# A change to a kernel

A Trainium2 kernel in raw Bass. Each change is traced through the code before it is run; then its result is given, and at the end why.

## The inputs

From the reference program:

~~~python
kernel_name = 'mk_lm_tower_d1_tok_ids768_r4_644d17'
~~~

The reference program's inputs, by name, type and shape:

~~~text
x: int32 [32, 256]
L0_tok_embedding: float32 [8000, 192]
L0_tok_pos_enc: float32 [256, 192]
L0_tok_ln_g: float32 [4, 192]
L0_tok_ln_b: float32 [4, 192]
L0_tok_Win: float32 [4, 384, 192]
L0_tok_b_in: float32 [4, 384]
L0_tok_convw: float32 [4, 192, 4]
L0_tok_convb: float32 [4, 192]
L0_tok_Wd: float32 [4, 192, 192]
L0_tok_bd: float32 [4, 192]
L0_tok_WB: float32 [4, 192, 192]
L0_tok_bB: float32 [4, 192]
L0_tok_WC: float32 [4, 192, 192]
L0_tok_bC: float32 [4, 192]
L0_tok_Wout: float32 [4, 192, 192]
L0_tok_bout: float32 [4, 192]
L0_attn_wq: float32 [192, 192]
L0_attn_bq: float32 [192]
L0_attn_wk: float32 [192, 192]
L0_attn_bk: float32 [192]
L0_attn_wv: float32 [192, 192]
L0_attn_bv: float32 [192]
L0_attn_wo: float32 [192, 192]
L0_attn_bo: float32 [192]
L0_ffn_weight_t: int8 [192, 192]
L0_ffn_bias: float32 [192]
~~~

## The kernel

This version passes the check below. Parts that the changes do not touch are left out, as marked.

~~~python
from contextlib import ExitStack
import numpy as np
import concourse.bass as bass
from concourse import mybir
F32 = mybir.dt.float32
I32 = mybir.dt.int32
U32 = mybir.dt.uint32
BF16 = mybir.dt.bfloat16
ALU = mybir.AluOpType
ACT = mybir.ActivationFunctionType
AX = mybir.AxisListType.X
P = 128
D = 192
HI, LO = 128, 64
S = 256
# ... lines 16 to 19 left out
Z_H, Z_LC, B_PAD, B_H, C_H, Z_COLS = 0, 128, 256, 448, 576, 704
B_LOW = (B_PAD + 64, B_PAD)
# ... lines 22 to 30 left out
def wait(eng, sem, value):
    if isinstance(value, int) and value <= 0:
        return
    eng.wait_ge(sem, value)
def build(nc, tokens, embedding, pos_enc, w_uv_d, w_z_d, w_o_d, gain_d, vec_d, bout, w_qkv_d, b_qkv_d, w_out_d,
          b_out_d, w_ffn_d, b_ffn_d, rope_d, out):
    L = w_uv_d.shape[1]
# ... lines 38 to 42 left out
    with ExitStack() as ctx:
# ... lines 44 to 47 left out
        def sem(name):
            return ctx.enter_context(nc.semaphore(name))
# ... lines 50 to 82 left out
        sums = sa("sums", [P, 2, UV_COLS])
# ... lines 84 to 88 left out
        w_z = sa("w_z", [P, 2, 2, Z_COLS], F32R)
        w_z_rest = sa("w_z_rest", [P, 2, 2, Z_COLS], F32R)
        ucr_h = sa("ucr_h", [P, 2, 2 * S], F32R)
        ucr_l = sa("ucr_l", [P, 2, 2 * S], F32R)
        ucr_r = sa("ucr_r", [P, 2, 2 * S], F32R)
# ... lines 94 to 110 left out
        cb_l = sa("cb_l", [P, 2, S])
        hc_h = sa("hc_h", [P, 2 * S])
        hc_l = sa("hc_l", [P, S])
        ysb = sa("ysb", [P, 2, CT])
        layers_memory.close()
        rows_memory.close()
        xs1 = sb("xs1", [P, 2, 2, 2 * D], F32R)
        h1_t = sb("h1_t", [P, 2, 3, P], F32R)
        st2 = sb("st2", [P, 4, 6])
        mv2 = sb("mv2", [P, 4, 2])
        lnt2 = sb("lnt2", [P, 3, 4])
        rstd2 = sb("rstd2", [P, 4])
        mx = sb("mx", [P, 2, 2, H])
        o_sum = sb("o_sum", [P, 2, H])
        qk_rows = sb("qk_rows", [P, 2, 2, 2 * D])
        parts = sb("parts", [P, 2, 2, 2, H, HS], F32R)
        v_rows = sb("v_rows", [P, 2, 2, D])
        v_aug = sb("v_aug", [P, 2, 2, H, 2 * DH])
        rot = sb("rot", [P, 2, 2 * H, 2, R])
        mx_t = sb("mx_t", [H, 2, S], F32R)
        q_t = sb("q_t", [P, 2, H // 2, S], F32R)
        k_t = sb("k_t", [P, 2, H // 2, S], F32R)
        probs = sb("probs", [P, 2, 2, 4 * S])
        o_t = sb("o_t", [P, 3 * S])
        o_rows = sb("o_rows", [P, 2, D])
        or_t = sb("or_t", [P, 2 * S])
        xn2 = sb("xn2", [P, 2, D])
        xq = sb("xq", [P, 2, D], BF16)
        xq_t = sb("xq_t", [P, 2 * S], BF16)
        y_out = sb("y_out", [P, 2, 2, D])
        banks = [ps(f"banks{i}") for i in range(4)]
        (B_UH, B_ZH, B_BH, B_BL, B_VH, B_UVL, B_ZCL, B_CH) = [banks[i // 2][:, i % 2, :] for i in range(8)]
        B_T = (B_BH, B_BL, B_CH)
        B_O = (B_UH, B_ZH)
        s_w = sem("s_w")
        s_tok = sem("s_tok")
        s_ident = sem("s_ident")
        s_identr = sem("s_identr")
        s_ones = sem("s_ones")
        s_pad = sem("s_pad")
        s_zero = sem("s_zero")
        s_nbd = sem("s_nbd")
        s_tokstep = sem("s_tokstep")
        s_tokT = sem("s_tokT")
        s_idx = sem("s_idx")
        s_idx4 = sem("s_idx4")
        s_emb = [sem(f"s_emb{k}") for k in range(FIRST)]
        s_pos = sem("s_pos")
        s_wo = sem("s_wo")
        s_layer = [sem(f"s_layer{l}") for l in range(L)]
        gain_spread = sem("gain_spread")
        sums_step = sem("sums_step")
        sums_ready = sem("sums_ready")
        means_done = sem("means_done")
        w_centred = sem("w_centred")
        w_biased = sem("w_biased")
        w_rounded = sem("w_rounded")
        w_split = sem("w_split")
        mean_spread = sem("mean_spread")
        qkv_means = sem("qkv_means")
        qkv_centred = sem("qkv_centred")
        qkv_rounded = sem("qkv_rounded")
        qkv_split = sem("qkv_split")
        x_loaded = sem("x_loaded")
        stats_done = sem("stats_done")
        var_ready = sem("var_ready")
        ln_step = sem("ln_step")
        rstd_ready = sem("rstd_ready")
        xs_rounded = sem("xs_rounded")
        xs_ready = sem("xs_ready")
        t_done = sem("t_done")
        ht_ready = sem("ht_ready")
        uh_done = sem("uh_done")
        ul_done = sem("ul_done")
        uv_done = sem("uv_done")
        u_saved = sem("u_saved")
        tap_first_h = sem("tap_first_h")
        tap_first_l = sem("tap_first_l")
        taps = sem("taps")
        uc_rounded = sem("uc_rounded")
        uc_ready = sem("uc_ready")
        sv_l_ready = sem("sv_l_ready")
        sv_ready = sem("sv_ready")
        zh_done = sem("zh_done")
        z_done = sem("z_done")
        dh_ready = sem("dh_ready")
        decay_ready = sem("decay_ready")
        b_done = sem("b_done")
        c_done = sem("c_done")
        inp_step = sem("inp_step")
        scan_step = sem("scan_step")
        hc_step = sem("hc_step")
        o_done = sem("o_done")
        y_copied = sem("y_copied")
        x_biased = sem("x_biased")
        x_updated = sem("x_updated")
        s_out = [sem(f"s_out{k}") for k in range(2)]
        s_w2 = sem("s_w2")
        s_const = sem("s_const")
        s_identb = sem("s_identb")
        mt_placed = [sem(f"mt_placed{k}") for k in range(2)]
        names = """stats2_done var2_ready ln2_step rstd2_ready xs1_rounded xn1_ready t1_done h1_ready qk_done qk_saved roped hi_ready parts_ready v_done v_saved
            v_placed tr_done tr_saved s_done max_done mt_done mt_saved st_done exp_done av_done
            ot_saved or_done o_step o_ready ott_done ott_saved wo_done x1_biased x1_ready xn2_ready
            q_step xq_ready xt_done xt_saved ff_done x2_biased y_ready""".split()
        (stats2_done, var2_ready, ln2_step, rstd2_ready, xs1_rounded, xn1_ready, t1_done, h1_ready, qk_done, qk_saved, roped, hi_ready, parts_ready, v_done, v_saved,
         v_placed, tr_done, tr_saved, s_done, max_done, mt_done, mt_saved, st_done, exp_done, av_done,
         ot_saved, or_done, o_step, o_ready, ott_done, ott_saved, wo_done, x1_biased, x1_ready, xn2_ready,
         q_step, xq_ready, xt_done, xt_saved, ff_done, x2_biased, y_ready) = [sem(name) for name in names]
        def half(b):
            return slice(b * LO, (b + 1) * LO)
        def tile_of(c, k):
            return bass.ds((c * CT + k) * D, D)
        def steps(eng, step):
            LEAD = 6
            for l in range(L):
                for k in range(LEAD):
                    m = l * NCH + k
                    step(lambda lag, m=m: item(m - lag), l, k)
                last = NCH - (4 if l == 0 else 2)
                with eng.Fori(0, (last - LEAD) // 2) as j:
                    for s in range(2):
                        base = LEAD + s
                        step(lambda lag, l=l, base=base, j=j: (
                            l * NCH + base - lag + 2 * j, l, base - lag + 2 * j, (base - lag) % 2), l, None)
                for m in range(l * NCH + last, (l + 1) * NCH):
                    step(lambda lag, m=m: item(m - lag), l, m - l * NCH)
            for m in range(ITEMS, ITEMS + 3):
                step(lambda lag, m=m: item(m - lag), L, m - ITEMS)
        def item(n):
            return (n, n // NCH, n % NCH, n % 2) if 0 <= n < ITEMS else None
        def first_of_layer(it):
            return isinstance(it[0], int) and it[2] == 0
        def ahead(n, k):
            return min(n + k, ITEMS) if isinstance(n, int) else n + k
        PREP_SUMS, PREP_MEANS, PREP_CENTRE, PREP_ROUND, PREP_SPLIT = 2, 3, 4, 5, 5
        PREP_LATER = 10
        QKV_MEANS, QKV_CENTRE, QKV_ROUND, QKV_SPLIT = (3, 4), (4, 5), 14, 15
        QKV_COLS = ((0, 2 * D), (2 * D, 3 * D))
        def prepared(l, k, place):
            return l + 1 if k == place + (PREP_LATER if l == 0 else 0) and l + 1 < L else None
        SEQ = NT // 2
        LEAD2 = 10
        EARLY = 2
        def steps2(eng, step):
            for m in range(EARLY, LEAD2):
                step(lambda lag, m=m: m if lag is None else seq(m - lag))
            with eng.Fori(0, (SEQ - LEAD2) // 2) as j:
                for s in range(2):
                    step(lambda lag, s=s, j=j: LEAD2 + s + 2 * j if lag is None else (
                        LEAD2 + s - lag + 2 * j, (LEAD2 + s - lag) % 2))
            for m in range(SEQ, SEQ + 7):
                step(lambda lag, m=m: m if lag is None else seq(m - lag))
        def seq(n):
            return (n, n % 2) if 0 <= n < SEQ else None
        def rows_of(n, k):
            return bass.ds((2 * n + k) * D, D)
        B_W, B_S, B_ST, B_OT, B_OT2 = (B_VH, B_UVL), (B_BH, B_BL), (B_UH, B_ZH), B_ZCL, B_CH
        B_SS, B_SST = banks[1][:], banks[0][:]
        B_H1, B_H2, B_MT, B_QK, B_OR, B_V, B_OTT, B_FF, B_WO = (
            B_W[1], B_W[0], B_W[0], (B_W[0], B_W[1]), (B_W[1], B_W[0]), B_W[0], B_W[1], B_W[1], B_W[1])
        B_HEADS = [B_W[k] for k in (0, 1, 0, 1, 0, 0)]
        B_XT = B_OT2[:, S:2 * S]
        block = ctx.enter_context(nc.Block())
        @block.sync
        def _(sp):
# ... lines 277 to 291 left out
            for k, (lo, hi) in enumerate(((0, P), (P, D))):
# ... lines 293 to 322 left out
        def _(pool):
# ... lines 324 to 343 left out
            for n in range(FIRST):
                wait(pool, s_idx4, n + 1)
                gather(n, n, n % 2)
                if n == 1:
                    for k, value in enumerate((EPS, -0.5, 1.5)):
# ... lines 349 to 358 left out
            def split_weights(l):
# ... lines 360 to 364 left out
                for k in range(2):
                    nc.gpsimd.tensor_tensor(w_z_rest[:, s, k, :], raw_z[:, k, :], w_z[:, s, k, :].bitcast(F32),
# ... lines 367 to 496 left out
                    add_rows(0, b_out, x1_biased)
                    inverse_deviation2(1)
                    rounded_there(1, seq(1))
                    round_rows2(seq(1))
                    attention_constants()
                elif l == L and k == 2:
                    for t in range(2):
                        rotate(seq(0), t)
                    for t in range(2):
                        pool.wait_ge(hi_ready, t + 1)
                        low_parts(0, t)
                    pool.wait_ge(xn1_ready, 2)
                    add_rows(1, b_out, x1_biased)
            steps(pool, step)
            def step2(at):
                inverse_deviation2(at(None))
                rounded_there(at(None), at(0))
                if at(1) is not None:
                    rotate(at(1), 0)
                round_rows2(at(0))
                it = at(3)
                if it is not None:
                    n, s = it
                    wait(pool, v_saved, n + 1)
                    wait(pool, av_done, 3 * (n - 1))
                    nc.gpsimd.tensor_tensor(
                        v_aug[:, s, :, :, 0:DH], v_rows[:, s].rearrange("p k (h d) -> p k h d", d=DH),
                        b_qkv[:, 2 * D:3 * D].rearrange("p (h d) -> p h d", d=DH)[:, None].broadcast_to([P, 2, H, DH]),
                        ALU.add).then_inc(v_placed, 1)
                it = at(1)
                if it is not None:
                    n, s = it
                    rotate(it, 1)
                    for t in range(2):
                        wait(pool, hi_ready, 2 * n + t + 1)
                        if t == 1 and at(0) is not None:
                            wait(pool, xn1_ready, at(0)[0] + 1)
                        low_parts(s, t)
                it = at(0)
                if it is not None:
                    n, s = it
                    if at(1) is None:
                        wait(pool, xn1_ready, n + 1)
                    add_rows(n, b_out, x1_biased)
                it = at(6)
                if it is not None:
                    n, s = it
                    wait(pool, xn2_ready, n + 1)
                    add_rows(n, b_ffn, x2_biased)
            steps2(pool, step2)
        @block.tensor
        def _(pe):
            pe.wait_ge(s_ident, 2)
            pe.wait_ge(s_tokstep, 4)
            nc.tensor.transpose(B_ZH[:, 0:NT], tok_n[:], ident[0:NT, 0:NT]).then_inc(s_tokT, 1)
            pe.wait_ge(s_ones, 1)
            pe.wait_ge(s_identr, 1)
            def means(l):
                pe.wait_ge(s_layer[l], W_LAYER)
                pe.wait_ge(gain_spread, 2)
                nc.tensor.matmul(B_VH[:, 0:UV_COLS], gain_rows[:, 0, :], raw_uv[:, 0, :], start=True, stop=False)
                nc.tensor.matmul(B_VH[:, 0:UV_COLS], gain_rows[0:LO, 1, :], raw_uv[0:LO, 1, :], start=False, stop=True)
                for g in range(3):
                    c = slice(g * P, (g + 1) * P)
                    o = B_VH[:, UV_COLS + g:UV_COLS + g + 1]
                    nc.tensor.matmul(o, raw_uv[:, 0, c], gain[:, l, 0, 1:2], start=True, stop=False)
                    last = nc.tensor.matmul(o, raw_uv[0:LO, 1, c], gain[0:LO, l, 1, 1:2], start=False, stop=True)
                last.then_inc(means_done, 1)
            def means_of_sums(l):
                pe.wait_ge(mean_spread, 1)
                pe.wait_ge(sums_ready, 2 * l)
                nc.tensor.matmul(B_ZCL[:, 0:UV_COLS], gain_rows[:, 0, :], sums[:, 0, :], start=True, stop=True)
                for g in range(3):
                    last = nc.tensor.matmul(B_ZCL[:, UV_COLS + g:UV_COLS + g + 1], sums[:, 1, g * P:(g + 1) * P],
                                            ones[:, 0:1], start=True, stop=True)
                last.then_inc(means_done, 1)
            def uv_product(l, col, out):
                c, s = slice(col, col + HI), l % 2
                passes = ((w_uv[:, s, 0, c], ht[0]), (w_uv[:, s, 1, c], ht[1]), (w_uv[:, s, 2, c], ht[2]),
                          (w_uv_rest[:, s, 0, c], ht[0]), (w_uv_rest[:, s, 1, c], ht[1]))
# ... lines 577 to 598 stand in the diff
                n, l, c, s = it
                if first_of_layer(it):
                    pe.wait_ge(w_split, 4 * (l + 1))
                wait(pe, ht_ready, n + 1)
                wait(pe, sv_l_ready, n)
                uv_product(l, UV_L, B_UVL).then_inc(ul_done, 1)
                wait(pe, sv_ready, n)
                uv_product(l, UV_V, B_VH).then_inc(uv_done, 1)
                wait(pe, x_updated, n - 2)
                uv_product(l, UV_H, B_UH).then_inc(uh_done, 1)
            def z_c(it, centred):
                if it is None:
                    return
# ... lines 612 to 623 stand in the diff
                n, l, c, s = it
                wait(pe, xs_ready, n + 1)
                wait(pe, inp_step, 2 * (n - 2))
                for g in range(3):
                    if g == 2:
                        wait(pe, hc_step, 2 * (n - 2) - 1)
                    for k in range(CT):
                        last = nc.tensor.transpose(B_T[g][:, k * P:(k + 1) * P].bitcast(F32R),
                                                   xs[:, k, g * P:(g + 1) * P], identr[:])
                last.then_inc(t_done, 1)
            def rows(it):
                if it is None:
                    return
                n, l, c, s = it
                if first_of_layer(it) and l == 0:
                    pe.wait_ge(s_wo, 16 * (1 + L))
                wait(pe, sv_ready, n + 1)
                wait(pe, x_updated, n)
                wait(pe, tap_first_h, ahead(n, 3))
                def out(k, y):
                    return B_O[k // 2][:, 2 * D + k % 2:2 * D + k % 2 + 1] if y else (
                        B_O[k // 2][:, (k % 2) * D:(k % 2 + 1) * D])
                def high(k):
                    return slice(k * P, (k + 1) * P)
                def low(k):
                    return slice((k % 2) * P, (k % 2 + 1) * P)
                for k in range(CT):
                    if k == 2:
                        wait(pe, dh_ready, ahead(n, 2))
                    nc.tensor.matmul(out(k, False), sv_h[:, s, high(k)], w_o[:, l, 0, :], start=(k % 2 == 0), stop=False,
                                     skip_group_check=True)
                wait(pe, hc_step, 2 * (n + 1))
                for k in range(CT):
                    nc.tensor.matmul(out(k, True), hc_h[:, high(k)], ones[:, 0:1], start=False, stop=False,
                                     skip_group_check=True)
                for k in (0, 2, 1, 3):
                    nc.tensor.matmul(out(k, False), sv_l[half(k // 2), s, low(k)], w_o[half(k // 2), l, 1, :],
                                     start=False, stop=True, skip_group_check=True)
                for k in (0, 2, 1, 3):
                    last = nc.tensor.matmul(out(k, True), hc_l[half(k // 2), low(k)], ones[half(k // 2), 0:1],
                                            start=False, stop=True, skip_group_check=True)
                last.then_inc(o_done, 1)
            def b_c(it):
                if it is None:
# ... lines 668 to 676 stand in the diff
                pe.wait_ge(mean_spread, 1)
                nc.tensor.matmul(B_ZCL[:, 0:hi - lo], gain_rows[:, 0, :], raw_qkv[:, 0, lo:hi], start=True, stop=False)
                nc.tensor.matmul(B_ZCL[:, 0:hi - lo], gain_rows[0:LO, 1, :], raw_qkv[0:LO, 1, lo:hi], start=False,
                                 stop=True).then_inc(qkv_means, 1)
            means(0)
            def rows_turned(src, dst, idn):
                for k in range(2):
                    nc.tensor.transpose(dst[:, k * P:(k + 1) * P], src[:, k, 0:HI], idn)
                for k in range(2):
                    last = nc.tensor.transpose(dst[0:LO, S + k * P:S + (k + 1) * P], src[:, k, HI:D], idn)
                return last
            def both_rows_times(turned, w, cols, dst):
                for k in range(2):
                    nc.tensor.matmul(dst[:, k * D:(k + 1) * D], turned[:, k * P:(k + 1) * P], w[:, 0, cols],
                                     start=(k == 0), stop=False, skip_group_check=True)
                for k in range(2):
                    last = nc.tensor.matmul(dst[:, k * D:(k + 1) * D], turned[0:LO, S + k * P:S + (k + 1) * P],
                                            w[0:LO, 1, cols], start=False, stop=True, skip_group_check=True)
                return last
            def turn_heads(it, g):
                if it is None:
                    return
                n, s = it
                wait(pe, parts_ready, 2 * (n + 1))
                for o in range(2):
                    for t in range(2):
                        last = nc.tensor.transpose(B_HEADS[g][:, (2 * o + t) * P:(2 * o + t + 1) * P].bitcast(F32R),
                                                   parts[:, s, t, o, 2 * g:2 * g + 2, :].rearrange("p h d -> p (h d)"),
                                                   identr[:])
                last.then_inc(tr_done, 1)
            def scores(it, g):
                if it is None:
                    return
                n, s = it
                wait(pe, tr_saved, 6 * n + g + 1)
                wait(pe, max_done, 6 * n + g)
                for t in range(2):
                    for j in range(2):
                        q = slice(HS * j, HS * j + HS)
                        last = nc.tensor.matmul(B_S[j][:, t * S:(t + 1) * S], q_t[q, s, g, t * P:(t + 1) * P],
                                                k_t[q, s, g, :], start=True, stop=True)
                last.then_inc(s_done, 1)
            def scores_t(it, g):
                if it is None:
                    return
                n, s = it
                wait(pe, mt_placed[s], 16 * (n - s) + 32)
                wait(pe, exp_done, 6 * n + g)
                for t in range(2):
                    for j in range(2):
                        q = slice(HS * j, HS * j + HS)
                        last = nc.tensor.matmul(B_ST[j][:, t * S:(t + 1) * S], k_t[q, s, g, t * P:(t + 1) * P],
                                                q_t[q, s, g, :], start=True, stop=True)
                last.then_inc(st_done, 1)
            def values(it, p):
                if it is None:
                    return
                n, s = it
                wait(pe, exp_done, 6 * n + 2 * p + 2)
                wait(pe, v_placed, n + 1)
                if p == 0:
                    wait(pe, ot_saved, n)
                bank, c = ((B_OT, 0), (B_OT, S), (B_OT2, 0))[p]
                for t in range(2):
                    for h in range(4):
                        last = nc.tensor.matmul(bank[32 * h:32 * h + 32, c:c + S], v_aug[:, s, t, 4 * p + h, :],
                                                probs[:, (s + p) % 2, h // 2,
                                                      (2 * (h % 2) + t) * S:(2 * (h % 2) + t + 1) * S],
                                                start=(t == 0), stop=(t == 1), skip_group_check=True)
                last.then_inc(av_done, 1)
            def turn_max(it):
                if it is None:
                    return
                n, s = it
                wait(pe, max_done, 6 * (n + 1))
                for t in range(2):
                    last = nc.tensor.transpose(B_MT[0:H, t * P:(t + 1) * P], mx[:, s, t, :], ident[:])
                last.then_inc(mt_done, 1)
            X1_PARTS = [(t_, g_) for t_ in range(2) for g_ in range(3)]
            def turn_x1(it, second):
# ... lines 757 to 760 left out
                for k, (t_, g_) in enumerate(X1_PARTS[4:] if second else X1_PARTS[:4]):
# ... lines 762 to 764 left out
            def qkv_product(t_, cols, dst):
                passes = ((0, w_qkv[:, 0, cols]), (1, w_qkv[:, 1, cols]), (2, w_qkv[:, 2, cols]),
                          (0, w_qkv_rest[:, 0, cols]), (1, w_qkv_rest[:, 1, cols]))
                for k, (g_, w) in enumerate(passes):
                    last = nc.tensor.matmul(dst, h1_t[:, t_, g_, :], w, start=(k == 0), stop=(k == len(passes) - 1))
                return last
            def project_qk(it, t):
# ... lines 772 to 775 left out
                qkv_product(t, slice(0, 2 * D), B_QK[t][:, 0:2 * D]).then_inc(qk_done, 1)
            def project_v(it):
# ... lines 778 to 780 left out
                for t in range(2):
                    last = qkv_product(t, slice(2 * D, 3 * D), B_V[:, t * D:(t + 1) * D])
# ... lines 783 to 798 left out
            def project_o(it):
# ... lines 800 to 803 left out
                both_rows_times(or_t, w_out, slice(0, D), B_WO).then_inc(wo_done, 1)
# ... lines 805 to 810 left out
            def feed_forward(it):
# ... lines 812 to 815 left out
                both_rows_times(xq_t, w_ffn, slice(0, D), B_FF).then_inc(ff_done, 1)
# ... lines 817 to 820 left out
            def step(at, l, k):
                first = l == L and k == 2
# ... lines 823 to 827 left out
                if first:
# ... lines 829 to 833 left out
                if first:
                    project_qk(seq(0), 0)
                b_c(at(3))
                if first:
# ... lines 838 to 912 left out
        def _(act):
# ... lines 914 to 918 left out
            def round_weights(l):
                s = l % 2
                wait(act, c_done, (l - 1) * NCH)
                act.wait_ge(s_layer[l], W_LAYER)
                for k in range(2):
                    act.activation(w_z[:, s, k, :], raw_z[:, k, :], ACT.Identity).then_inc(w_rounded, 1)
# ... lines 925 to 929 left out
            def save_u(it, part):
# ... lines 931 to 933 left out
                if part:
                    wait(act, ul_done, n + 1)
                    wait(act, taps, 6 * n)
                    for b in range(2):
                        last = act.activation(u_l[half(b), 3:3 + S], B_UVL[0:LO, b * S:(b + 1) * S], ACT.Identity,
# ... lines 939 to 945 left out
            def first_tap(it, part):
# ... lines 947 to 949 left out
                if part:
                    wait(act, uc_ready, n - 1)
                    wait(act, inp_step, 2 * (n - 1))
                    for b in range(2):
                        last = act.activation(uc_l[half(b), s], B_UVL[0:LO, b * S:(b + 1) * S], ACT.Identity,
# ... lines 955 to 959 left out
            def decay(it):
# ... lines 961 to 963 left out
                wait(act, zh_done, n + 1)
                wait(act, scan_step, 2 * (n - 1))
                act.activation(dc_h[:, s], B_ZH[:].rearrange("p (b t) -> p b t", b=2), ACT.Sigmoid, scale=-1.0,
                               bias=v(l, 0, V_BD)).then_inc(dh_ready, 1)
                wait(act, z_done, n + 1)
                for b in range(2):
                    act.activation(dc_l[half(b), s], B_ZCL[0:LO, b * S:(b + 1) * S], ACT.Sigmoid, scale=-1.0,
                                   bias=v(l, 1, V_BD)[0:LO])
                wait(act, hc_step, 2 * (n - 1))
                for b in range(2):
                    last = act.activation(cb_l[half(b), s], B_ZCL[LO:P, b * S:(b + 1) * S], ACT.Identity,
# ... lines 975 to 994 left out
            def round_uc(it):
# ... lines 996 to 999 left out
                wait(act, c_done, n - 1)
                for b in range(2):
                    last = act.activation(ucr_l[half(b), s, b * S:(b + 1) * S], uc_l[half(b), s], ACT.Identity)
                last.then_inc(uc_rounded, 1)
                wait(act, taps, 6 * n + 6)
                act.activation(ucr_h[:, s, :], uc_h[:, s].rearrange("p b t -> p (b t)"), ACT.Identity
                               ).then_inc(uc_rounded, 1)
            def gates(it):
# ... lines 1008 to 1012 left out
                for b in range(2):
                    last = act.activation(sv_l[half(b), s, :], B_UVL[LO:P, b * S:(b + 1) * S], ACT.Sigmoid,
# ... lines 1015 to 1018 left out
            def turned(src, dst, t_sem, n, done):
                wait(act, t_sem, n + 1)
                act.activation(dst[:, 0:S], src[:, 0:S], ACT.Identity)
                act.activation(dst[0:LO, S:2 * S], src[0:LO, S:2 * S], ACT.Identity).then_inc(done, 1)
# ... lines 1023 to 1125 left out
        def _(dve):
# ... lines 1127 to 1138 left out
            nc.vector.tensor_copy(idx[:, 0:NT], B_ZH[:, 0:NT]).then_inc(s_idx, 1)
# ... lines 1140 to 1147 left out
            def centre_weights(l):
                dve.wait_ge(means_done, l + 1)
                bank = B_VH if l == 0 else B_ZCL
                for k in range(3):
                    nc.vector.scalar_tensor_tensor(out=raw_uv[:, k, :], in0=raw_uv[:, k, :], scalar=gain[:, l, k, 0:1],
                                                   in1=bank[:, 0:UV_COLS], op0=ALU.mult,
                                                   op1=ALU.subtract).then_inc(w_centred, 1)
                whole, low, high = slice(0, P), slice(0, LO), slice(LO, P)
                for part, which, rows, g in ((0, V_BU, whole, 0), (1, V_BU, low, 1), (1, V_BV, high, 1),
                                             (0, V_BV, whole, 2)):
                    b = v(l, part, which)[rows]
                    last = nc.vector.tensor_tensor(b, b, bank[rows, UV_COLS + g:UV_COLS + g + 1], ALU.add)
# ... lines 1160 to 1166 left out
            def split_weights():
# ... lines 1168 to 1171 left out
                for k in range(2):
                    nc.vector.tensor_tensor(w_z_rest[:, 0, k, :], raw_z[:, k, :], w_z[:, 0, k, :].bitcast(F32),
                                            ALU.subtract).then_inc(w_split, 1)
            def centre_qkv(part):
                lo, hi = QKV_COLS[part]
                dve.wait_ge(qkv_means, part + 1)
                for p in range(3):
                    nc.vector.tensor_tensor(raw_qkv[:, p, lo:hi], raw_qkv[:, p, lo:hi], B_ZCL[:, 0:hi - lo],
# ... lines 1180 to 1244 left out
            def rest_of_uc(it, part):
# ... lines 1246 to 1249 left out
                if part == 0:
                    nc.vector.tensor_tensor(ucr_r[:, s, :], uc_h[:, s].rearrange("p b t -> p (b t)"),
                                            ucr_h[:, s, :].bitcast(F32), ALU.subtract).then_inc(uc_ready, 1)
                else:
                    for b in range(2):
                        q = slice(b * S, (b + 1) * S)
                        nc.vector.tensor_tensor(ucr_l[half(1 - b), s, q], uc_l[half(b), s],
                                                ucr_l[half(b), s, q].bitcast(F32), ALU.subtract)
# ... lines 1258 to 1260 left out
            def recurrence_high(it):
# ... lines 1262 to 1264 left out
                wait(dve, b_done, n + 1)
                nc.vector.scalar_tensor_tensor(out=inp_h[:], in0=B_BH[:].rearrange("p (b t) -> p b t", b=2),
                                               scalar=v(l, 0, V_BB), in1=uc_h[:, s], op0=ALU.add,
                                               op1=ALU.mult).then_inc(inp_step, 1)
                nc.vector.scalar_tensor_tensor(out=inp_l[:], in0=B_BL[:, 0:S], scalar=v(l, 1, V_BB), in1=uc_l[:, s],
# ... lines 1270 to 1277 left out
            def recurrence_rest(it):
# ... lines 1279 to 1284 left out
                wait(dve, c_done, n + 1)
                wait(dve, o_done, n)
                wait(dve, scan_step, 2 * n + 1)
                nc.vector.scalar_tensor_tensor(out=hc_h[:], in0=B_CH[:], scalar=v(l, 0, V_BC),
# ... lines 1289 to 1321 left out
            def norm_statistics(first, second):
                for it, k0 in ((first, 0), (second, 2)):
# ... lines 1324 to 1327 left out
            def norm_variances(first, second):
                for it, k0 in ((first, 0), (second, 2)):
# ... lines 1330 to 1333 left out
            def norm_rows(m, it, k0, dst, done):
# ... lines 1335 to 1341 left out
                last.then_inc(done, 1)
# ... lines 1343 to 1468 left out
            def step2(at):
                m, first, second = at(None), at(0), at(6)
# ... lines 1471 to 1473 left out
                norm = first is not None or second is not None
# ... lines 1475 to 1480 left out
                if norm:
                    norm_statistics(first, second)
# ... lines 1483 to 1489 left out
                if norm:
                    norm_variances(first, second)
# ... lines 1492 to 1504 left out
                rest_of_rows2(m, first)
# ... lines 1506 to 1525 left out
def kernel(**inputs):
# ... lines 1527 to 1532 left out
    def columns(m, order):
        mats = [m[k][:, :HI] if high else m[k][:, HI:] for k, high in order]
# ... lines 1535 to 1538 left out
    uv = _np.stack([uv[:HI], _np.concatenate([uv[HI:], uv[:LO]], axis=0), uv[LO:]], axis=2)
    mats["0"] = _np.zeros_like(mats["B"])
    z = columns(mats, (("z", 1), ("z", 0), ("C", 0), ("0", 0), ("B", 0), ("0", 0), ("B", 1), ("C", 1)))
    z = _np.stack([z[:HI], _np.concatenate([z[HI:], z[HI:]], axis=0)], axis=2)
    wo = g["L0_tok_Wout"].transpose(2, 0, 1)
    wo = _np.stack([wo[:HI], _np.concatenate([wo[HI:], wo[HI:]], axis=0)], axis=2)
    ln = _np.stack([g["L0_tok_ln_g"], g["L0_tok_ln_b"]], axis=-1).transpose(1, 0, 2)
    ln = _np.stack([ln[:HI], _np.concatenate([ln[HI:], ln[:LO]], axis=0), ln[LO:]], axis=2)
    qkv = _np.concatenate([g["L0_attn_wq"], g["L0_attn_wk"], g["L0_attn_wv"]], axis=0).T
    qkv = _np.stack([qkv[:HI], _np.concatenate([qkv[HI:], qkv[:LO]], axis=0), qkv[LO:]], axis=1)
# ... lines 1549 to 1552 left out
    vec = _np.stack([vec[:HI], _np.concatenate([vec[HI:], vec[HI:]], axis=0)], axis=2)
# ... lines 1554 to 1569 left out
~~~

## The check

Each version is built for the chip and then run in the instruction-level simulator with its race detector on. The run must end, and the outputs must be finite and agree with the reference within bounds. A version can fail by a data race, a semaphore race, a deadlock, NaN or inf, wrong values, a read of memory that it has not written, or a refusal by the build. The simulator fills memory that was never written with NaN and refuses most reads of bytes that still belong to an earlier tile. The race detector takes semaphore waits and drains, with what follows from them, as order. Queue order serves between TensorE's matmuls and transposes, except in the row-tile case below; on another engine it does not order a compute instruction's write after an earlier compute instruction's read, whatever the distance. It also counts as data races, when nothing orders them, two engines on one PSUM bank and 32-partition quadrant, reads included; two matmuls from different row tiles of one tiling mode into one bank and quadrant; and two Pool instructions in which different Q7 cores both read or both write the same 16 partitions, the cores being counted from each operand's start partition. A wait on an engine's compute instruction covers its earlier compute instructions. Most reads of SBUF or PSUM bytes last written under another tensor's name are refused, padding included.

## Change 1, to the kernel above

~~~diff
--- before.py
+++ after.py
@@ -577,22 +577,21 @@
                 for k, (w, r) in enumerate(passes):
                     last = nc.tensor.matmul(out[:], w, r[:], start=(k == 0), stop=(k == len(passes) - 1))
                 return last
-            def z_product(l, col, b, out):
-                c, s = slice(col, col + HI), l % 2
-                passes = ((w_z[:, s, 0, c], ucr_h), (w_z[:, s, 1, c], ucr_l), (w_z[:, s, 0, c], ucr_r),
-                          (w_z_rest[:, s, 0, c], ucr_h), (w_z_rest[:, s, 1, c], ucr_l))
+            def full_passes(l, col, s, q, out, first, last):
+                c, w_s = slice(col, col + HI), l % 2
+                passes = ((w_z[:, w_s, 0, c], ucr_h), (w_z[:, w_s, 1, c], ucr_l), (w_z[:, w_s, 0, c], ucr_r),
+                          (w_z_rest[:, w_s, 0, c], ucr_h))
                 for k, (w, r) in enumerate(passes):
-                    last = nc.tensor.matmul(out[:], w, r[:, b, :], start=(k == 0), stop=(k == len(passes) - 1))
-                return last
-            def b_low_product(l, s, out):
-                for b in range(2):
-                    c, w_s, q = slice(B_LOW[b], B_LOW[b] + HI), l % 2, slice(b * S, (b + 1) * S)
-                    passes = ((w_z[:, w_s, 0, c], ucr_h), (w_z[:, w_s, 1, c], ucr_l), (w_z[:, w_s, 0, c], ucr_r),
-                              (w_z_rest[:, w_s, 0, c], ucr_h), (w_z_rest[:, w_s, 1, c], ucr_l))
-                    for k, (w, r) in enumerate(passes):
-                        last = nc.tensor.matmul(out[:, 0:S], w, r[:, s, q], start=(b == 0 and k == 0),
-                                                stop=(b == 1 and k == len(passes) - 1))
-                return last
+                    done = nc.tensor.matmul(out, w, r[:, s, q], start=first and k == 0,
+                                            stop=last and k == len(passes) - 1, skip_group_check=True)
+                return done
+            def low_pass(l, col, s, b, out, first, last):
+                c, w_s = slice(col, col + HI), l % 2
+                return nc.tensor.matmul(out, w_z_rest[half(b), w_s, 1, c], ucr_l[half(b), s, b * S:(b + 1) * S],
+                                        start=first, stop=last, skip_group_check=True)
+            BOTH = slice(0, 2 * S)
+            def seq_of(bank, b):
+                return bank[:, b * S:(b + 1) * S]
             def uv(it):
                 if it is None:
                     return
@@ -612,12 +611,16 @@
                 n, l, c, s = it
                 wait(pe, uc_ready, n + 1)
                 wait(pe, x_updated, n - 1)
-                z_product(l, Z_H, s, B_ZH).then_inc(zh_done, 1)
                 wait(pe, decay_ready, n)
                 if centred is not None:
                     pe.wait_ge(w_centred, 3 * (centred + 1))
                     pe.wait_ge(w_biased, 2 * centred + 1)
-                z_product(l, Z_LC, s, B_ZCL).then_inc(z_done, 1)
+                low_pass(l, Z_H, s, 0, seq_of(B_ZH, 0), True, False)
+                low_pass(l, Z_LC, s, 1, seq_of(B_ZCL, 1), True, False)
+                full_passes(l, Z_H, s, BOTH, B_ZH[:], False, False)
+                low_pass(l, Z_H, s, 1, seq_of(B_ZH, 1), False, True).then_inc(zh_done, 1)
+                low_pass(l, Z_LC, s, 0, seq_of(B_ZCL, 0), False, False)
+                full_passes(l, Z_LC, s, BOTH, B_ZCL[:], False, True).then_inc(z_done, 1)
             def transposes(it):
                 if it is None:
                     return
@@ -668,9 +671,16 @@
                     return
                 n, l, c, s = it
                 wait(pe, ht_ready, ahead(n, 3))
-                z_product(l, B_H, s, B_BH)
-                b_low_product(l, s, B_BL).then_inc(b_done, 1)
-                z_product(l, C_H, s, B_CH).then_inc(c_done, 1)
+                low_pass(l, B_H, s, 0, seq_of(B_BH, 0), True, False)
+                low_pass(l, C_H, s, 1, seq_of(B_CH, 1), True, False)
+                full_passes(l, B_H, s, BOTH, B_BH[:], False, False)
+                low_pass(l, B_LOW[0], s, 0, B_BL[:, 0:S], True, False)
+                low_pass(l, B_H, s, 1, seq_of(B_BH, 1), False, True)
+                for b in range(2):
+                    full_passes(l, B_LOW[b], s, slice(b * S, (b + 1) * S), B_BL[:, 0:S], False, False)
+                low_pass(l, C_H, s, 0, seq_of(B_CH, 0), False, False)
+                low_pass(l, B_LOW[1], s, 1, B_BL[:, 0:S], False, True).then_inc(b_done, 1)
+                full_passes(l, C_H, s, BOTH, B_CH[:], False, True).then_inc(c_done, 1)
             def qkv_mean(part):
                 lo, hi = QKV_COLS[part]
                 pe.wait_ge(s_w2, W2_ALL)
~~~

### Trace

1. The diff, hunk by hunk.
- Hunk 1: `z_product` and `b_low_product` give way to `full_passes` (four 128-row matmuls) and `low_pass` (one 64-row matmul on `w_z_rest[half(b), w_s, 1, c]` and `ucr_l[half(b), s, b*S:(b+1)*S]`). `BOTH` and `seq_of` are added.
- Hunk 2: `z_c` is reordered over B_ZH and B_ZCL. All its matmuls now stand behind `decay_ready`, `w_centred` and `w_biased`. `zh_done` moves onto a `low_pass`.
- Hunk 3: `b_c` is reordered over B_BH, B_BL and B_CH. `b_done` moves onto a `low_pass`; `c_done` stays last.

2. Shapes and legality. With LO = 64, `half(0)` is partitions 0:64 and `half(1)` is 64:128. In `low_pass` the stationary operand is [64, 128] and the moving one [64, 256]; both start on the same partition, 0 or 64. The output is [128, 256] fp32, half of one 512-column bank. The Trainium skill, TensorE: Matmul & The Clock Gate, states that the row position is taken from the operands' start partition, at 0/32/64/96. So b = 0 is row tile 0 and b = 1 is row tile 64 of a mode with 64 rows and 128 columns. Both operands are SBUF tensors of F32R, both starts are in the legal set, and the output starts at partition 0.

3. Who writes the bytes read? `w_z_rest[:, s, k, :]` is written on all 128 partitions by `split_weights`. `round_uc` writes `ucr_l[half(b), s, b*S:(b+1)*S]` under that name. The old fifth pass read all of `ucr_l[:, s, :]` behind `wait(pe, uc_ready, n + 1)`. The new reads are a subset of those bytes behind that same wait, so no unwritten read arises.

4. Values. For columns of sequence b, `ucr_l[half(b)]` holds the rounded part and `ucr_l[half(1 - b)]` holds the remainder (`rest_of_uc`). The host duplicates `z[HI:]` over both halves. The old fifth pass gave rest·rounded + rest·remainder; the new one keeps rest·rounded. The dropped term is a product of two rounding remainders. The high part already leaves out the same product, since there is no `w_z_rest` × `ucr_r` pass. The loss is second order.

5. Accumulation bits. The Trainium skill, PSUM — Partial Sum Buffer, states that a first matmul clears the bits of the whole bank on the quadrants it writes, and that a later matmul overwrites where the bit is clear and adds where it is set.
- B_ZH: the first `low_pass` clears the bank and sets columns 0:256. Pass 0 of `full_passes` adds on 0:256 and overwrites 256:512. The last `low_pass` adds on 256:512.
- B_ZCL and B_CH mirror this, starting on 256:512.
- B_BH follows the B_ZH pattern.
- B_BL: `start=True` once on 0:256, then eight full passes and one low pass add.
Each of these is its own bank (`banks[i // 2][:, i % 2, :]`), so no start clears another group. The sums come out as intended.

6. Do two row tiles write one bank unordered? The PE queue of `z_c` for one item:
- 1: low, tile 0, B_ZH[:, 0:256]
- 2: low, tile 64, B_ZCL[:, 256:512]
- 3 to 6: full, B_ZH
- 7: low, tile 64, B_ZH[:, 256:512], increments `zh_done`
- 8: low, tile 0, B_ZCL[:, 0:256]
- 9 to 12: full, B_ZCL, increments `z_done`

Neighbouring low passes (1, 2) and (7, 8) go to different banks. But 1 and 7 both write B_ZH on partitions 0:128, all four quadrants, from row tiles 0 and 64 of the same 64-row mode. No wait and no drain stands between them; only matmuls 2 to 6 do. Matmuls 2 and 8 form the same pair on B_ZCL. The check counts two matmuls from different row tiles of one tiling mode into one bank and quadrant as a race, and queue order does not serve across row tiles. Disjoint columns do not help, because the unit is bank × quadrant.

7. Does the chain through the full-array matmuls order 1 before 7? Matmul 1 to 3 and matmul 6 to 7 are pairs of different tiling modes. If each counts as queue order and the detector composes them, 1 precedes 7. The check lets what follows from semaphore waits and drains count as order. It grants queue order only as serving between TensorE instructions and excepts row tiles. It gives no composition of queue order that lifts the exception, and the pair (1, 7) itself falls under it. The PSUM page leaves synchronisation between row tiles to software and warns that such a collision raises an error or gives silently wrong sums. In the passing `rows`, tile `half(k // 2)` always writes `B_O[k // 2]`: tile 0 to B_UH, tile 64 to B_ZH, one tile per bank. The new code is the first printed place where both 64-row tiles meet in one bank within one wait-free run. No printed line closes the pair.

8. The same in `b_c`. Queue: low tile 0 B_BH; low tile 64 B_CH; four full B_BH; low tile 0 B_BL; low tile 64 B_BH; eight full B_BL; low tile 0 B_CH; low tile 64 B_BL (`b_done`); four full B_CH (`c_done`). The cross-tile pairs are B_BH (1st and 8th), B_CH (2nd and 17th) and B_BL (7th and 18th). The only wait, `wait(pe, ht_ready, ahead(n, 3))`, precedes them all. Three more open pairs per item.

9. Cross-engine order and deadlock.
- `wait(pe, decay_ready, n)` now precedes the B_ZH writes as well. For n = 0 it is skipped; for n = 1 it needs `decay(0)`, which needs `zh_done` ≥ 1 and `z_done` ≥ 1 from `z_c(0)`, earlier in the PE queue. For a middle or last item the pattern is the same with n - 1.
- `zh_done` for item n now comes after these waits. ACT's `decay(n - 1)` precedes `decay(n)` and does not need `zh_done` = n + 1, so no cycle appears in the printed lines. The full ACT and DVE step orders are left out.
- B_CH is now written before `b_done`. The guard `ht_ready` ≥ n + 3 precedes every matmul of `b_c`, and the old code had no further wait before the B_CH product.
- `zh_done` sits on the last write of B_ZH, `z_done` on the last of B_ZCL, `b_done` after the last of B_BH and B_BL, and `c_done` on the last of B_CH. A wait on an engine's compute instruction covers its earlier compute instructions.
- Each semaphore still gains one per item, so the counts are unchanged.

10. Weighing. Operands, written bytes, accumulation bits, values and counts all hold. The open finding is the cross-row-tile write into one bank, present on every item and every schedule. It should be met first in `z_c` for item 0, on B_ZH, between `low_pass(l, Z_H, s, 0, ...)` and `low_pass(l, Z_H, s, 1, ...)`. The chance of a pass rests on the detector accepting the intervening full-array matmuls as order. The forecast is a data race.

Verdict before the run: it fails with a data race (chance of passing: 36 in 100).

### Result

The version failed with a data race.

~~~text
PsumBankConflict: PSUM bank conflict (core 0): PE WRITE(banks0) and the earlier PE WRITE(banks0) both use PSUM bank 1, partitions 0-31, and nothing orders them: the earlier instruction is PE instruction #64 and engine PE is only synchronized with PE instructions through #48. PSUM collision: two Tensor Engine matmuls from different row tiles (stationary operands at SBUF partitions 0 and 64, tiling mode 64x128) write the same PSUM bank quadrant (partitions 0-127 and 0-127) without ordering. The PE array runs different row tiles of one tiling mode concurrently; on trn2 this is NRT error 1004 (PSUM_COLLISION) at 4 or more fp32 columns per matmul and silently wrong sums at 1-2 columns.
Prior Instruction I-2325 :  PE Matmult wait:S[uc_ready]>=1 out=[dt.float32@banks0_set+512:[[1024, 128], [1, 256]]] in=[dt.float32r@ucr_l_set:[[1024, 64], [1, 256]], dt.float32r@w_z_rest_set+704:[[2816, 64], [1, 128]]] start_tensor_calc=True stop_tensor_calc=False tile_size=(64, 128) tile_position=(0, 0) 
Current Instruction I-2331 :  PE Matmult out=[dt.float32@banks0_set+768:[[1024, 128], [1, 256]]] in=[dt.float32r@ucr_l_set+65792:[[1024, 64], [1, 256]], dt.float32r@w_z_rest_set+180928:[[2816, 64], [1, 128]]] start_tensor_calc=False stop_tensor_calc=True tile_size=(64, 128) tile_position=(64, 0)  update:S[zh_done]++1
~~~

## Trying a fix

Steps 6 and 8 found it: I-2325 (`tile_position=(0, 0)`) is matmul 1, I-2331 (`(64, 0)`) matmul 7, both on B_ZH, bank 1 of `banks0`. Order known only through #48 shows #64 uncovered. Semaphore waits on early low passes must close these pairs and `b_c`'s three.

~~~diff
--- before.py
+++ after.py
@@ -198,4 +198,6 @@
         b_done = sem("b_done")
         c_done = sem("c_done")
+        z_low_done = sem("z_low_done")
+        b_low_done = sem("b_low_done")
         inp_step = sem("inp_step")
         scan_step = sem("scan_step")
@@ -617,6 +619,7 @@
                     pe.wait_ge(w_biased, 2 * centred + 1)
                 low_pass(l, Z_H, s, 0, seq_of(B_ZH, 0), True, False)
-                low_pass(l, Z_LC, s, 1, seq_of(B_ZCL, 1), True, False)
+                low_pass(l, Z_LC, s, 1, seq_of(B_ZCL, 1), True, False).then_inc(z_low_done, 1)
                 full_passes(l, Z_H, s, BOTH, B_ZH[:], False, False)
+                wait(pe, z_low_done, n + 1)
                 low_pass(l, Z_H, s, 1, seq_of(B_ZH, 1), False, True).then_inc(zh_done, 1)
                 low_pass(l, Z_LC, s, 0, seq_of(B_ZCL, 0), False, False)
@@ -673,10 +676,12 @@
                 wait(pe, ht_ready, ahead(n, 3))
                 low_pass(l, B_H, s, 0, seq_of(B_BH, 0), True, False)
-                low_pass(l, C_H, s, 1, seq_of(B_CH, 1), True, False)
+                low_pass(l, C_H, s, 1, seq_of(B_CH, 1), True, False).then_inc(b_low_done, 1)
                 full_passes(l, B_H, s, BOTH, B_BH[:], False, False)
-                low_pass(l, B_LOW[0], s, 0, B_BL[:, 0:S], True, False)
+                wait(pe, b_low_done, 2 * n + 1)
+                low_pass(l, B_LOW[0], s, 0, B_BL[:, 0:S], True, False).then_inc(b_low_done, 1)
                 low_pass(l, B_H, s, 1, seq_of(B_BH, 1), False, True)
                 for b in range(2):
                     full_passes(l, B_LOW[b], s, slice(b * S, (b + 1) * S), B_BL[:, 0:S], False, False)
+                wait(pe, b_low_done, 2 * n + 2)
                 low_pass(l, C_H, s, 0, seq_of(B_CH, 0), False, False)
                 low_pass(l, B_LOW[1], s, 1, B_BL[:, 0:S], False, True).then_inc(b_done, 1)
~~~

Each wait covers the counted low pass and everything before it, so all five cross-tile pairs gain order; every wait follows its own increment in the PE queue, so none can block. Counts grow by one and two per item. Remaining risks are two more semaphores, and order between items or with `qkv_mean` on B_ZCL that rests on left-out waits; existing evacuation waits likely supply it. The sums do not change. Chance of passing: 85 in 100.

The patched version passed the check.

The pass confirms that the waits order all the cross-tile pairs under the check, and it shows no hidden fault; the patched version was not run on a chip. The patch cures the fault and keeps every low pass. The first wait in `b_c` also holds the B_BL low pass. None of the five pairs needs that write held there, but the place of the wait puts the low pass's own increment of `b_low_done` after a wait that does not count it. The forecast guessed at left-out waits, as its "likely" says.

## Why change 1 failed

The rule is in the check and in the Trainium skill, PSUM — Partial Sum Buffer: two row tiles of one tiling mode must not use one bank and quadrant together, and software must order them. Disjoint columns do not help. Before the change, `z_product` and `b_low_product` used 128-row matmuls alone, so queue order served. Such a collision harms trn2; whether these two overlap across four full-array matmuls is unsettled (not run).

The trace in hindsight. One line of step 5 is false: B_ZCL and B_CH do not mirror B_ZH. There the second `low_pass` comes before `full_passes`, so it overwrites columns 0:256, where the bits are clear, and all four full matmuls add; the sums still come out as intended. Step 6 decided it by pairing matmuls 1 and 7 on B_ZH. The result settles the doubt of step 7: the detector does not take the full-array matmuls in between as order. The pairs in step 8 (1st and 8th, 2nd and 17th, 7th and 18th) recount correctly; no run reports them, and the patched version orders them and the B_ZCL pair. It keeps the operands, start flags, dropped term and moved `decay_ready` wait, so its pass bears out in the simulator that these build, read written bytes, give sums within the bounds and do not deadlock. Step 9 rested partly on left-out ACT and DVE step orders.

To carry over. When a change splits a matmul over different row tiles of one tiling mode, such as 64-row matmuls that start at partitions 0 and 64, list the PSUM bank and quadrants each one writes. Where two row tiles write one bank and quadrant, look for a wait or a drain that orders the earlier matmul's completion before the later matmul; full-array matmuls queued between them did not count as order in this check.
